# A change to a kernel

A Trainium2 kernel in raw Bass. Each change is traced through the code before it is run; then its result is given, and at the end why.

## The inputs

From the reference program:

~~~python
kernel_name = 'mk_flamingo_gated_d2_seqx_r8_8b016d'
~~~

The reference program's inputs, by name, type and shape:

~~~text
x: float32 [32, 128, 128]
ctx_1024: float32 [32, 77, 128]
g_xattn: float32 [2]
g_ffn: float32 [2]
L0_xattn_Wq: float32 [128, 512]
L0_xattn_Wk: float32 [128, 512]
L0_xattn_Wv: float32 [128, 512]
L0_xattn_Wo: float32 [512, 128]
L0_xattn_bo: float32 [128]
L0_ffn_Wr: float32 [8, 128]
L0_ffn_br: float32 [8]
L0_ffn_Wl1: float32 [8, 128, 512]
L0_ffn_bl1: float32 [8, 512]
L0_ffn_Wl2: float32 [8, 256, 128]
L0_ffn_bl2: float32 [8, 128]
L0_ffn_biases_N: float32 [8]
L1_xattn_Wq: float32 [128, 128]
L1_xattn_bq: float32 [128]
L1_xattn_Wk: float32 [128, 128]
L1_xattn_bk: float32 [128]
L1_xattn_Wv: float32 [128, 128]
L1_xattn_bv: float32 [128]
L1_xattn_Wo: float32 [128, 128]
L1_xattn_bo: float32 [128]
L1_ffn_router_w: float32 [8, 128]
L1_ffn_w1: float32 [8, 128, 256]
L1_ffn_w2: float32 [8, 256, 128]
~~~

## The kernel

This version passes the check below. Parts that the changes do not touch are left out, as marked.

~~~python
from contextlib import ExitStack
import concourse.bass as bass
from concourse import mybir
ALU = mybir.AluOpType
ACT = mybir.ActivationFunctionType
AX = mybir.AxisListType
F32 = mybir.dt.float32
F32R = mybir.dt.float32r
U32 = mybir.dt.uint32
P = 128
EPS = 1e-5
PSUM_BANK = 512
PSUM_BANKS = 8
class Lane:
    def __init__(self, name, counts, semaphore):
        self.name, self.counts, self.semaphore = name, counts, semaphore
        self.steps, self.waited = [], {}
    def wait(self, *tickets):
        for ticket in tickets:
            if ticket is not None and self.waited.get(ticket[0], 0) < ticket[1]:
                self.waited[ticket[0]] = ticket[1]
                self.steps.append(("wait", *ticket, 0))
    def run(self, emit, *tickets, signal=None, by=1):
        self.wait(*tickets)
        self.steps.append(("do", emit, signal, by))
        if signal is None:
            return None
        self.semaphore(signal)
        self.counts[signal] = self.counts.get(signal, 0) + by
        return signal, self.counts[signal]
    def play(self, eng):
        for kind, what, arg, by in self.steps:
            if kind == "wait":
                eng.wait_ge(self.semaphore(what), arg)
            else:
                ins = what(eng)
                if arg is not None:
                    ins.then_inc(self.semaphore(arg), by)
def flamingo_two_layers(nc, a, out):
    x_dram, ctx_dram = a["x"], a["ctx_1024"]
    NSEQ, SEQ, D = x_dram.shape
    _, NKEY, _ = ctx_dram.shape
    INNER0 = a["L0_xattn_Wq"].shape[1]
    NEXP, _, TWOH0 = a["L0_ffn_Wl1"].shape
    HID1 = a["L1_ffn_w1"].shape[2]
    DK0, DK1 = 64, 8
    NH0, NH1 = INNER0 // DK0, D // DK1
    GS = 4
    NG = NSEQ // GS
    GT = GS * SEQ
    GK = GS * NKEY
    CTX_ROWS = NSEQ * NKEY
    CTX_BLOCKS = (CTX_ROWS + P - 1) // P
    ROW1 = 32
    UH = 8
    assert SEQ == P and D == P and GT == PSUM_BANK and NH0 == UH and NH1 == 2 * UH
    assert TWOH0 == 4 * P and HID1 == 2 * P and NEXP == 8
    with ExitStack() as stack:
        def sbuf(name, shape, dt=F32):
            return stack.enter_context(nc.sbuf_tensor(name, shape, dt))
        semaphores = {}
        def semaphore(name):
            if name not in semaphores:
                semaphores[name] = stack.enter_context(nc.semaphore(name))
            return semaphores[name]
        counts = {}
        sync = Lane("sync", counts, semaphore)
        pe = Lane("pe", counts, semaphore)
        act = Lane("act", counts, semaphore)
        dve = Lane("dve", counts, semaphore)
        pool = Lane("pool", counts, semaphore)
        def load(lane, dst, src, name, scattered=False):
            return lane.run(lambda e: e.dma_start(dst, src, allow_slow_non_contiguous=scattered),
                            signal="in_" + name, by=16)
        x_res = sbuf("x_res", [P, NSEQ, D])
        ident = sbuf("ident", [P, P])
        iota8 = sbuf("iota8", [P, NEXP])
        gates_raw = sbuf("gates_raw", [P, 4])
        gates = sbuf("gates", [P, 4])
        minus_half = sbuf("minus_half", [P, GS])
        ctx_th = sbuf("ctx_th", [P, CTX_ROWS], F32R)
        ctx_tl = sbuf("ctx_tl", [P, CTX_ROWS], F32R)
        BLOCKS = (INNER0 // P, 1)
        wq_h = [sbuf(f"wq{l}_h", [P, BLOCKS[l], P], F32R) for l in (0, 1)]
        wq_l = [sbuf(f"wq{l}_l", [P, BLOCKS[l], P], F32R) for l in (0, 1)]
        wk_h = [sbuf(f"wk{l}_h", [P, BLOCKS[l], P], F32R) for l in (0, 1)]
        wk_l = [sbuf(f"wk{l}_l", [P, BLOCKS[l], P], F32R) for l in (0, 1)]
        wv0_h = sbuf("wv0_h", [P, INNER0], F32R)
        wv0_l = sbuf("wv0_l", [P, INNER0], F32R)
        wv1 = sbuf("wv1", [P, D])
        wo = [sbuf("wo0", [P, 4, D]), sbuf("wo1", [P, 1, D])]
        bq1 = sbuf("bq1", [P, 1])
        bk1 = sbuf("bk1", [P, 1])
        bv1 = sbuf("bv1", [NKEY, D])
        bo = [sbuf("bo0", [P, D]), sbuf("bo1", [P, D])]
        up_h = sbuf("up_h", [P, NEXP, TWOH0], F32R)
# ... lines 97 to 110 left out
        xt_l = sbuf("xt_l", [P, 2, GT], F32R)
        v0 = sbuf("v0", [NKEY, 2, NH0, DK0 + 1])
        v1 = sbuf("v1", [NKEY, 2, NH1, DK1 + 1])
        prob = sbuf("prob", [P, 2, UH, NKEY])
        prob_t = sbuf("prob_t", [NKEY, 2, UH, SEQ])
        row_max = sbuf("row_max", [P, 2, UH])
        inv_sum = sbuf("inv_sum", [P, 2, NH1])
        o_sb = sbuf("o_sb", [P, 2, INNER0])
        o_t = sbuf("o_t", [P, 2, 4, SEQ])
        scores = sbuf("scores", [P, 2, GS, NEXP])
        ranked = sbuf("ranked", [P, 2, GS, NEXP])
        top_val = sbuf("top_val", [P, 2, GS, 8])
# ... lines 123 to 126 left out
        hot_d = sbuf("hot_d", [P, 2, GS, NEXP])
        hot_s = sbuf("hot_s", [P, 2, GS, NEXP])
        lead = sbuf("lead", [P, 2, GS])
        lead_w = sbuf("lead_w", [P, 2, GS])
        ew = sbuf("ew", [P, 2, GS, 32])
        ew_t = sbuf("ew_t", [P, 2, P])
        acted = sbuf("acted", [P, 2, 2, GT])
        hidden = sbuf("hidden", [P, 2, 2, GT])
        up_raw = sbuf("up_raw", [P, 2, TWOH0])
        layer0_only = ExitStack()
        q0_t = layer0_only.enter_context(nc.sbuf_tensor("q0_t", [P, 2, 4, GT], F32))
        k0_diag = layer0_only.enter_context(nc.sbuf_tensor("k0_diag", [P, 2, 4, GS, 2, NKEY], F32))
        layer0_only.close()
        q1_t = sbuf("q1_t", [P, 2, 2, GT], F32R)
        k1_t = sbuf("k1_t", [P, 2, 2, GK], F32R)
        k1_diag = sbuf("k1_diag", [P, 2, 2, NH1, NKEY], F32R)
        banks = stack.enter_context(nc.psum_tensor("banks", [P, PSUM_BANKS, PSUM_BANK], F32))
        def past(tickets, n, *rest, first=None):
            return first if n < 0 else tickets[(n, *rest) if rest else n]
        def split_weight(lane, name, stage, hi, lo, *after):
            th = lane.run(lambda e: e.tensor_copy(hi, stage), *after, signal=name + "_hi")
            return lane.run(lambda e: e.tensor_tensor(lo, stage, hi.bitcast(F32), ALU.subtract), th,
                            signal=name + "_lo")
        raw = [view[:, i, j, :] for view in (acted, hidden) for i in (0, 1) for j in (0, 1)]
        t_ctx = []
        ctx_flat = ctx_dram.rearrange("b k d -> (b k) d")
        full_blocks = CTX_ROWS // P
        ctx_stage = q0_t[:, :, :, :].rearrange("p a b c -> p (a b c)").rearrange("p (n d) -> p n d", d=D)
        t_x = []
        xg = x_dram.rearrange("b p d -> p b d")
        t_x.append(load(sync, x_res[:, 0:GS, :], xg[:, 0:GS, :], "x0"))
        t_ctx_full = load(act, ctx_stage[:, 0:full_blocks, :],
                          ctx_flat[0:full_blocks * P, :].rearrange("(n p) d -> p n d", p=P), "ctx")
# ... lines 160 to 163 left out
        for slot, (name, src) in enumerate((("wq0", a["L0_xattn_Wq"]), ("wk0", a["L0_xattn_Wk"]),
                                            ("wv0", a["L0_xattn_Wv"]))):
            raw_w[name] = raw[slot]
            t_raw[name] = load(sync, raw_w[name], src, name)
        t_gates_x = load(sync, gates_raw[:, 0:2], a["g_xattn"].partition_broadcast(P), "g_xattn")
        t_gates_f = load(sync, gates_raw[:, 2:4], a["g_ffn"].partition_broadcast(P), "g_ffn")
        t_bo = [load(sync, bo[l][:, :], a[f"L{l}_xattn_bo"].partition_broadcast(P), f"bo{l}") for l in (0, 1)]
        t_wo = [load(sync, wo[l][:, :, :], a[f"L{l}_xattn_Wo"].rearrange("(t p) n -> p t n", p=P), f"wo{l}")
                for l in (0, 1)]
        for g in range(1, NG):
            t_x.append(load(sync, x_res[:, g * GS:(g + 1) * GS, :], xg[:, g * GS:(g + 1) * GS, :], f"x{g}"))
        for slot, name in ((3, "Wq"), (4, "Wk")):
            key = name.lower() + "1"
            raw_w[key] = raw[slot][:, 0:D]
            t_raw[key] = load(sync, raw_w[key], a[f"L1_xattn_{name}"], key)
        t_wv1 = load(sync, wv1[:, :], a["L1_xattn_Wv"], "wv1")
        t_bv1 = load(sync, bv1[:, :], a["L1_xattn_bv"].partition_broadcast(NKEY), "bv1")
        t_ident0 = pool.run(lambda e: e.memset(ident[:, :], 0.0), signal="ident")
        t_ident = pool.run(lambda e: e.affine_select(
            out=ident[:, :], in_=ident[:, :], compare_op=ALU.not_equal, fill=1.0, base=0,
            pattern=[[-1, P]], channel_multiplier=1), t_ident0, signal="ident")
        t_mhalf = pool.run(lambda e: e.memset(minus_half[:, :], -0.5), signal="constants")
        t_const = t_mhalf
        for e8 in range(NEXP):
            t_const = pool.run(lambda e, e8=e8: e.memset(iota8[:, e8:e8 + 1], float(e8)), signal="constants")
        for t in (v0[:, :, :, DK0:], v1[:, :, :, DK1:]):
            t_const = pool.run(lambda e, t=t: e.memset(t, 1.0), signal="constants")
        t_const = pool.run(lambda e: e.memset(ew[:, :, :, :], 0.0), signal="constants")
        load(sync, bq1[:, :], a["L1_xattn_bq"].rearrange("(p o) -> p o", o=1), "bqk1", scattered=True)
        t_bqk1 = load(sync, bk1[:, :], a["L1_xattn_bk"].rearrange("(p o) -> p o", o=1), "bqk1", scattered=True)
        t_db_zero = pool.run(lambda e: e.memset(down_bias[:, :, :], 0.0), signal="constants")
        t_k0_zero = pool.run(lambda e: e.memset(k0_diag[:, :, :, :, :, :], 0.0), signal="k0_zero")
        t_g0 = act.run(lambda e: e.activation(gates[:, :], gates_raw[:, :], ACT.Tanh), t_gates_x, t_gates_f,
                       signal="gates")
        t_bo_g = [pool.run(lambda e, l=l: e.tensor_scalar(bo[l][:, :], bo[l][:, :], gates[:, l:l + 1], None,
                                                          ALU.mult), t_g0, t_bo[l], signal="bo_gated")
                  for l in (0, 1)]
        GEN = (6, 7)
        gen_free = {6: None, 7: None}
        gen_turn = [0]
        def gen_bank():
            n = GEN[gen_turn[0] % 2]
            gen_turn[0] += 1
            return n, gen_free[n]
        t_ctx_t = []
        for first in range(0, CTX_BLOCKS, 4):
            n, free = gen_bank()
            last = min(first + 4, CTX_BLOCKS)
            for j in range(first, last):
                rows = min(P, CTX_ROWS - j * P)
                t = pe.run(lambda e, j=j, rows=rows, n=n, first=first: e.transpose(
                    banks[:, n, (j - first) * P:(j - first) * P + rows], ctx_stage[0:rows, j, :],
                    ident[0:rows, 0:rows]), free, t_ident, t_ctx_full, t_ctx_tail,
                    signal="ctx_transposed" if j == last - 1 else None)
            c0, c1 = first * P, min(last * P, CTX_ROWS)
            th = act.run(lambda e, n=n, c0=c0, c1=c1: e.activation(ctx_th[:, c0:c1], banks[:, n, 0:c1 - c0],
                                                                   ACT.Copy), t, signal="ctx_th")
            tl = dve.run(lambda e, n=n, c0=c0, c1=c1: e.tensor_tensor(
                ctx_tl[:, c0:c1], banks[:, n, 0:c1 - c0], ctx_th[:, c0:c1].bitcast(F32), ALU.subtract), th,
                signal="ctx_tl")
            gen_free[n] = tl
            t_ctx_t.append(tl)
        t_ctx_all_transposed = t
        def ctx_ready(row_end):
            return t_ctx_t[min((row_end - 1) // (4 * P), len(t_ctx_t) - 1)]
        t_w = {}
        for name, hi, lo, lane in (("wq0", wq_h[0], wq_l[0], pool), ("wk0", wk_h[0], wk_l[0], dve)):
            t_w[name] = split_weight(lane, name, raw_w[name].rearrange("p (a b) -> p a b", a=4),
                                     hi[:, :, :], lo[:, :, :], t_raw[name])
        t_w["wv0"] = split_weight(dve, "wv0", raw_w["wv0"], wv0_h[:, :], wv0_l[:, :], t_raw["wv0"])
        def split_layer1_attention_weights():
            for name, hi, lo in (("wq1", wq_h[1], wq_l[1]), ("wk1", wk_h[1], wk_l[1])):
                t_w[name] = split_weight(pool, name, raw_w[name], hi[:, 0, :], lo[:, 0, :], t_raw[name])
        up_raw_free = {}
        t_up = {}
        t_small = {}
        def load_experts(layer, after):
            width = TWOH0 if layer == 0 else HID1
            src_up = a["L0_ffn_Wl1"] if layer == 0 else a["L1_ffn_w1"]
            src_down = a["L0_ffn_Wl2"] if layer == 0 else a["L1_ffn_w2"]
            t_small["down", layer] = load(sync, down[layer][:, :, :, :],
                                          src_down.rearrange("e (t p) d -> p e t d", p=P), f"down{layer}")
            src_router = a["L0_ffn_Wr"] if layer == 0 else a["L1_ffn_router_w"]
            t_r = load(sync, router[layer][:, :], src_router.rearrange("n d -> d n"), f"router{layer}",
                       scattered=True)
            t_small["router", layer] = split_weight(pool, f"router{layer}", router[layer][:, :],
                                                    router_h[layer][:, :], router_l[layer][:, :], t_r)
            if layer == 0:
                load(sync, up_bias[:, :, :], a["L0_ffn_bl1"].rearrange("e (t p) -> p e t", p=P), "moe_bias",
                     scattered=True)
                for i in range(4):
                    sync.wait(t_db_zero)
                    load(sync, down_bias[32 * i:32 * i + NEXP, i, :], a["L0_ffn_bl2"], "moe_bias")
                load(sync, router_b[:, :], a["L0_ffn_br"].partition_broadcast(P), "moe_bias")
                t_small["bias"] = load(sync, select_b[:, :], a["L0_ffn_biases_N"].partition_broadcast(P),
                                       "moe_bias")
            for e8 in range(NEXP):
                slot = e8 % 2
                stage = up_raw[:, slot, 0:width]
                first_after = up_raw_free.get(slot)
                t_in = sync.run(lambda e, stage=stage, e8=e8: e.dma_start(stage, src_up[e8]), first_after,
                                *(after if e8 == 0 else ()), signal=f"in_up_slot{slot}", by=16)
                t_up[layer, e8] = split_weight(pool, "up_split", stage, up_h[:, e8, 0:width],
                                               up_l[:, e8, 0:width], t_in, *(after if e8 == 0 else ()))
                up_raw_free[slot] = t_up[layer, e8]
# ... lines 269 to 289 left out
        def normalize(g, s):
            for j in range(GS):
                b = g * GS + j
                t = dve.run(lambda e, b=b, j=j: e.tensor_scalar(
                    x_norm[:, s, j, :], x_res[:, b, :], mean_var[:, s, j, 0:1], rstd[:, s, j:j + 1],
                    ALU.subtract, ALU.mult), norm_ready[s], ln_free[s], x_ready[b], signal="ln_out")
                x_read[b] = t
            norm_ready[s] = t
        def transpose_norm(s):
            t_norm = norm_ready[s]
            n, free = gen_bank()
            for j in range(GS):
                t = pe.run(lambda e, j=j: e.transpose(banks[:, n, j * P:(j + 1) * P], x_norm[:, s, j, :],
                                                      ident[:, :]), t_norm, free, t_ident,
                           signal="ln_transposed" if j == GS - 1 else None)
            ln_free[s] = t
            t_h = act.run(lambda e: e.activation(xt_h[:, s, :], banks[:, n, :], ACT.Copy), t, xt_done[s],
                          signal="xt_h")
            t_l = dve.run(lambda e: e.tensor_tensor(xt_l[:, s, :], banks[:, n, :], xt_h[:, s, :].bitcast(F32),
                                                    ALU.subtract), t_h, xt_done[s], signal="xt_l")
            gen_free[n] = t_l
            xt_ready[s] = (t_h, t_l)
        norm_ready = {}
        ln_free = {0: None, 1: None}
        def three_pass(outp, wh, wl, xh, xl, tickets, signal):
            pe.run(lambda e: e.matmul(outp, wh, xh, start=True, stop=False), *tickets)
            pe.run(lambda e: e.matmul(outp, wl, xh, start=False, stop=False))
            return pe.run(lambda e: e.matmul(outp, wh, xl, start=False, stop=True), signal=signal)
        S_BANK = (0, 1)
        PT_BANK = (2, 3)
        O_BANK = (4, 5)
        def attention(layer, state):
            DK = (DK0, DK1)[layer]
            NH = (NH0, NH1)[layer]
            DV1 = DK + 1
            HALVES = NH // UH
            v_sb = (v0, v1)[layer]
            SCALE = float(DK) ** -0.5
            nblk_o = (4, 1)[layer]
            def heads(half):
                for slot in range(UH):
                    yield slot, UH * half + slot, slot // 4, slot % 4
            units = [(b, h) for b in range(NSEQ) for h in range(HALVES)]
            q_ready, k_ready, v_ready = {}, {}, {}
            scores_done = {}
            pv_done, prob_t_read = {}, {}
            sub_done, exp_done, pt_done, pt_copied, norm_done, ot_ready, y_done = {}, {}, {}, {}, {}, {}, {}
            ot_read, k1_copied = {}, {}
            last_unit = lambda b: b * HALVES + HALVES - 1
            slot_of = {}
            def q_block(g, blk):
                s = slot_of[g]
                n, free = gen_bank()
                old = past(scores_done, last_unit(g * GS - GS - 1) if g >= 2 else -1, first=state["q_free"])
                t = three_pass(banks[:, n, :], wq_h[layer][:, blk, :], wq_l[layer][:, blk, :],
                               xt_h[:, s, :], xt_l[:, s, :], (free, *xt_ready[s], t_w[f"wq{layer}"]), "q_proj")
                if blk == nblk_o - 1:
                    xt_done[s] = t
                if layer == 0:
                    t = act.run(lambda e: e.activation(q0_t[:, g % 2, blk, :], banks[:, n, :], ACT.Copy), t, old,
                                signal="q_t")
                else:
                    t = act.run(lambda e: e.activation(q1_t[:, g % 2, 0, :], banks[:, n, :], ACT.Identity,
                                                       bias=bq1[:, 0:1]), t, old, t_bqk1, signal="q_t")
                    t = dve.run(lambda e: e.scalar_tensor_tensor(
                        q1_t[:, g % 2, 1, :], banks[:, n, :], bq1[:, 0:1], q1_t[:, g % 2, 0, :].bitcast(F32),
                        ALU.add, ALU.subtract), t, old, t_bqk1, signal="q_tl")
                gen_free[n] = t
                q_ready[g] = t
            def k_block(g, blk):
                c0 = g * GK
                n, free = gen_bank()
                t = three_pass(banks[:, n, 0:GK], wk_h[layer][:, blk, :], wk_l[layer][:, blk, :],
                               ctx_th[:, c0:c0 + GK], ctx_tl[:, c0:c0 + GK],
                               (free, ctx_ready(c0 + GK), t_w[f"wk{layer}"]), "k_proj")
                if layer == 0:
                    old = past(scores_done, last_unit(g * GS - GS - 1) if g >= 2 else -1, first=t_k0_zero)
                    for k in (0, 1):
                        rows = slice(DK0 * k, DK0 * (k + 1))
                        t = act.run(lambda e, k=k, rows=rows: e.activation(
                            k0_diag[rows, g % 2, blk, :, k, :],
                            banks[rows, n, 0:GK].rearrange("p (j n) -> p j n", n=NKEY), ACT.Copy), t if k == 0 else None,
                            old, signal="k_t")
                else:
                    old = past(k1_copied, g * GS - GS - 1 if g >= 2 else -1, first=state["q_free"])
                    t = act.run(lambda e: e.activation(k1_t[:, g % 2, 0, :], banks[:, n, 0:GK], ACT.Identity,
                                                       bias=bk1[:, 0:1]), t, old, t_bqk1, signal="k_t")
                    t = dve.run(lambda e: e.scalar_tensor_tensor(
                        k1_t[:, g % 2, 1, :], banks[:, n, 0:GK], bk1[:, 0:1], k1_t[:, g % 2, 0, :].bitcast(F32),
                        ALU.add, ALU.subtract), t, old, t_bqk1, signal="k_tl")
                gen_free[n] = t
                k_ready[g] = t
            def spread_k(b):
                g, j = b // GS, b % GS
                for h in range(NH):
                    rows = slice(DK1 * h, DK1 * (h + 1))
                    t = sync.run(lambda e, h=h, rows=rows: e.dma_start(
                        k1_diag[rows, b % 2, :, h, :].bitcast(F32),
                        k1_t[rows, g % 2, :, j * NKEY:(j + 1) * NKEY].bitcast(F32)),
                        k_ready[g], past(scores_done, last_unit(b - 2) if b >= 2 else -1, first=state["k1_zero"]),
                        signal=f"k1_diag{b % 2}", by=16)
                k1_copied[b] = t
            def v_proj(b):
                c0 = b * NKEY
                n, free = gen_bank()
                old = past(pv_done, last_unit(b - 2) if b >= 2 else -1)
                if layer == 0:
                    t = three_pass(banks[0:NKEY, n, :], ctx_th[:, c0:c0 + NKEY], ctx_tl[:, c0:c0 + NKEY],
                                   wv0_h[:, :], wv0_l[:, :], (free, ctx_ready(c0 + NKEY), t_w["wv0"]), "v_proj")
                    t = dve.run(lambda e: e.tensor_copy(
                        v0[:, b % 2, :, 0:DK0], banks[0:NKEY, n, :].rearrange("p (h d) -> p h d", d=DK0)),
                        t, old, signal="v")
                else:
                    pe.run(lambda e: e.matmul(banks[0:NKEY, n, 0:D], ctx_th[:, c0:c0 + NKEY].bitcast(F32),
                                              wv1[:, :], start=True, stop=False), free, ctx_ready(c0 + NKEY), t_wv1)
                    t = pe.run(lambda e: e.matmul(banks[0:NKEY, n, 0:D], ctx_tl[:, c0:c0 + NKEY].bitcast(F32),
                                                  wv1[:, :], start=False, stop=True), signal="v_proj")
                    t = dve.run(lambda e: e.tensor_tensor(
                        v1[:, b % 2, :, 0:DK1], banks[0:NKEY, n, 0:D].rearrange("p (h d) -> p h d", d=DK1),
                        bv1[:, :].rearrange("p (h d) -> p h d", d=DK1), ALU.add), t, old, t_bv1, signal="v")
                gen_free[n] = t
                v_ready[b] = t
            def score(u):
                b, half = units[u]
                g, j = b // GS, b % GS
                tok = slice(j * SEQ, (j + 1) * SEQ)
                free = past(sub_done, u - 1, first=state["s_free"])
                if layer == 0:
                    for blk in range(4):
                        c0 = 2 * (blk % 2) * NKEY
                        t = pe.run(lambda e, blk=blk, c0=c0: e.matmul(
                            banks[:, S_BANK[blk // 2], c0:c0 + 2 * NKEY], q0_t[:, g % 2, blk, tok],
                            k0_diag[:, g % 2, blk, j, :, :].rearrange("p h n -> p (h n)"), start=True, stop=True),
                            q_ready[g], k_ready[g], free, signal="scores" if blk == 3 else None)
                else:
                    passes = [(0, 0, 0), (0, 1, 0), (0, 0, 1), (0, 1, 1), (1, 0, 0), (1, 0, 1)]
                    for i, (q_part, k_part, k) in enumerate(passes):
                        h0 = UH * half + 4 * k
                        t = pe.run(lambda e, q_part=q_part, k_part=k_part, k=k, h0=h0: e.matmul(
                            banks[:, S_BANK[k], 0:4 * NKEY], q1_t[:, g % 2, q_part, tok],
                            k1_diag[:, b % 2, k_part, h0:h0 + 4, :].rearrange("p h n -> p (h n)"),
                            start=(q_part, k_part) == (0, 0), stop=q_part == 1),
                            q_ready[g], k1_copied[b], free, signal="scores" if i == 5 else None)
                scores_done[u] = t
                s_view = banks[:, S_BANK[0]:S_BANK[1] + 1, 0:4 * NKEY].rearrange("p k (s n) -> p k s n", n=NKEY)
                m_view = row_max[:, u % 2, :].rearrange("p (k s) -> p k s", k=2)
                p_view = prob[:, u % 2, :, :].rearrange("p (k s) n -> p k s n", k=2)
                t = dve.run(lambda e: e.tensor_reduce(m_view, s_view, AX.X, ALU.max), t, signal="row_max")
                t = dve.run(lambda e: e.tensor_tensor(
                    p_view, s_view, m_view.unsqueeze(3).to_broadcast([P, 2, 4, NKEY]), ALU.subtract), t,
                    past(pt_done, u - 2), signal="shifted")
                sub_done[u] = t
                exp_done[u] = act.run(lambda e: e.activation(prob[:, u % 2, :, :], prob[:, u % 2, :, :], ACT.Exp,
                                                             scale=SCALE), t, signal="exp")
            def transpose_prob(u):
                for k in (0, 1):
                    for place in range(4):
                        t = pe.run(lambda e, k=k, place=place: e.transpose(
                            banks[0:NKEY, PT_BANK[k], place * SEQ:(place + 1) * SEQ],
                            prob[:, u % 2, 4 * k + place, :], ident[:, :]),
                            exp_done[u], past(pt_copied, u - 1, k, first=state["pt_free"][k]),
                            signal="prob_transposed" if place == 3 else None)
                    dst = prob_t[:, u % 2, 4 * k:4 * k + 4, :].rearrange("p s n -> p (s n)")
                    if k == 0 or (layer == 1 and u % 2 == 0):
                        pt_copied[u, k] = act.run(lambda e, dst=dst, k=k: e.activation(
                            dst, banks[0:NKEY, PT_BANK[k], :], ACT.Copy), t, past(pv_done, u - 2), signal="prob_t_act")
                    else:
                        pt_copied[u, k] = dve.run(lambda e, dst=dst, k=k: e.tensor_copy(
                            dst, banks[0:NKEY, PT_BANK[k], :]), t, past(pv_done, u - 2), signal="prob_t_dve")
                pt_done[u] = t
            def weigh_values(u):
                b, half = units[u]
                for slot, head, k, place in heads(half):
                    if layer == 0:
                        dst = banks[:, O_BANK[k], place * DV1:(place + 1) * DV1]
                        old = past(norm_done, b - 1, first=state["o_free"])
                    else:
                        dst = banks[:, O_BANK[b % 2], head * DV1:(head + 1) * DV1]
                        old = past(norm_done, b - 2, first=state["o_free"])
                    t = pe.run(lambda e, dst=dst, slot=slot, head=head: e.matmul(
                        dst, prob_t[:, u % 2, slot, :], v_sb[:, b % 2, head, :], start=True, stop=True),
                        pt_copied[u, 0], pt_copied[u, 1], v_ready[b], old,
                        signal="pv" if slot == UH - 1 else None)
                pv_done[u] = t
                if half < HALVES - 1:
                    return
                s = b % 2
                if layer == 0:
                    o_view = banks[:, O_BANK[0]:O_BANK[1] + 1, 0:4 * DV1].rearrange("p k (s d) -> p k s d", d=DV1)
                    inv = inv_sum[:, s, 0:UH].rearrange("p (k s) -> p k s", k=2)
                    dst = o_sb[:, s, :].rearrange("p (k s d) -> p k s d", k=2, d=DK)
                    t = dve.run(lambda e: e.reciprocal(inv, o_view[:, :, :, DK]), t, signal="inv_sum")
# ... lines 482 to 484 left out
                else:
# ... lines 486 to 489 left out
                    t = dve.run(lambda e: e.tensor_tensor(
                        dst, o_view[:, :, 0:DK], inv.unsqueeze(2).to_broadcast([P, NH, DK]), ALU.mult), t,
                        past(ot_read, b - 2), signal="o_norm")
                norm_done[b] = t
            def transpose_o(b):
                n, free = gen_bank()
                for blk in range(nblk_o):
                    t = pe.run(lambda e, blk=blk: e.transpose(banks[:, n, blk * P:(blk + 1) * P],
                                                              o_sb[:, b % 2, blk * P:(blk + 1) * P], ident[:, :]),
                               norm_done[b], free, signal="o_transposed" if blk == nblk_o - 1 else None)
                ot_read[b] = t
                t = act.run(lambda e: e.activation(
                    o_t[:, b % 2, 0:nblk_o, :].rearrange("p s n -> p (s n)"), banks[:, n, 0:nblk_o * P], ACT.Copy),
                    t, past(y_done, b - 2), signal="o_t")
                gen_free[n] = t
                ot_ready[b] = t
                x_ready[b] = pool.run(lambda e: e.tensor_tensor(x_res[:, b, :], x_res[:, b, :], bo[layer][:, :],
                                                                ALU.add), x_read[b], t_bo[layer], signal="x_bias")
            def project_o(b):
                n, free = gen_bank()
                for blk in range(nblk_o):
                    t = pe.run(lambda e, blk=blk: e.matmul(banks[:, n, 0:D], o_t[:, b % 2, blk, :],
                                                           wo[layer][:, blk, :], start=blk == 0,
                                                           stop=blk == nblk_o - 1),
                               ot_ready[b], free, t_wo[layer], signal="y" if blk == nblk_o - 1 else None)
                y_done[b] = t
                t = dve.run(lambda e: e.scalar_tensor_tensor(
                    x_res[:, b, :], banks[:, n, 0:D], gates[:, layer:layer + 1], x_res[:, b, :],
                    ALU.mult, ALU.add), t, x_ready[b], t_g0, signal="x_attn")
                gen_free[n] = t
                x_ready[b] = t
            def prepare(g):
                yield lambda: slot_of.__setitem__(g, layernorm_group(g))
                for blk in range(nblk_o):
                    yield lambda blk=blk: k_block(g, blk)
                    if blk == 0:
                        yield lambda: normalize(g, slot_of[g])
                    if blk == min(1, nblk_o - 1):
                        yield lambda: transpose_norm(slot_of[g])
                for blk in range(nblk_o):
                    yield lambda blk=blk: q_block(g, blk)
            def steps():
                for task in prepare(0):
                    task()
                    yield
                per = GS * HALVES
                U = len(units)
                pending = []
                if layer == 1:
                    spread_k(0)
                for u in range(U + 4):
                    if u < U:
                        b, half = units[u]
                        if u % per == 0 and b // GS + 1 < NG:
                            pending = list(prepare(b // GS + 1))
                        score(u)
                        left = per - u % per
                    if 0 <= u - 2 < U:
                        weigh_values(u - 2)
                    if u < U and half == 0:
                        v_proj(b)
                    if 0 <= u - 1 < U:
                        transpose_prob(u - 1)
                    if u < U:
                        for _ in range(-(-len(pending) // left)):
                            pending.pop(0)()
                        if layer == 1 and half == HALVES - 1 and b + 1 < NSEQ:
                            spread_k(b + 1)
                    if u - 3 >= 0 and u - 3 < U and units[u - 3][1] == HALVES - 1:
                        transpose_o(units[u - 3][0])
                    if u - 4 >= 0 and units[u - 4][1] == HALVES - 1:
                        project_o(units[u - 4][0])
                    yield
                state["q_free"] = scores_done[U - 1]
                state["s_free"] = sub_done[U - 1]
                state["pt_free"] = (pt_copied[U - 1, 0], pt_copied[U - 1, 1])
                state["o_free"] = norm_done[NSEQ - 1]
            return steps()
        UP_BANK = (0, 1, 2, 3)
        Y_BANK = (4, 5)
        def moe(layer, banks_free):
            func = (ACT.Silu, ACT.Gelu)[layer]
            up_free = {n: banks_free for n in UP_BANK}
# ... lines 573 to 577 left out
            slot_of = {}
            up_last_read = None
            t_down_done = {}
            acc_done = {}
            def route(g):
                s = slot_of[g]
                n, free = gen_bank()
                for j in range(GS):
                    th, tl = xt_h[:, s, j * P:(j + 1) * P], xt_l[:, s, j * P:(j + 1) * P]
                    t = three_pass(banks[:, n, j * NEXP:(j + 1) * NEXP], th, tl, router_h[layer][:, :],
                                   router_l[layer][:, :], (free, *xt_ready[s], t_small["router", layer]), "router")
                sc, rk = scores[:, s, :, :], ranked[:, s, :, :]
                lg = banks[:, n, 0:GS * NEXP].rearrange("p (j e) -> p j e", e=NEXP)
                old = past(acc_done, g - 2)
                if layer == 0:
                    bias3 = lambda v: v[:, :].unsqueeze(1).to_broadcast([P, GS, NEXP])
                    t = dve.run(lambda e: e.tensor_tensor(sc, lg, bias3(router_b), ALU.add), t, t_small["bias"], old,
                                signal="route")
                    gen_free[n] = t
                    t = dve.run(lambda e: e.tensor_tensor(rk, sc, bias3(select_b), ALU.add), t, signal="route")
                else:
                    t = dve.run(lambda e: e.tensor_copy(sc, lg), t, old, signal="route")
                    gen_free[n] = t
                    rk = sc
                t_rk = t
# ... lines 603 to 707 left out
            def norm(g):
                slot_of[g] = layernorm_group(g)
            def steps():
# ... lines 711 to 716 left out
                for i, (g, e8) in enumerate(order):
                    up(g, e8)
                    if i:
                        down_proj(*order[i - 1])
                        if order[i - 1][1] == NEXP - 1:
                            finish(order[i - 1][0])
                    if e8 == 1 and layer == 0:
                        down_biases(g)
                    if g + 1 < NG:
# ... lines 726 to 736 left out
            def finish(g):
                if layer == 0:
                    return
                t_out.append(sync.run(lambda e: e.dma_start(
                    out.rearrange("b p d -> p b d")[:, g * GS:(g + 1) * GS, :], x_res[:, g * GS:(g + 1) * GS, :]),
                    *[x_ready[g * GS + j] for j in range(GS)], signal="out", by=16))
            def free_tickets():
                return tuple(t for v in (*up_free.values(), *y_free.values()) for t in v), up_last_read
            return steps(), free_tickets
        t_out = []
        def drive(steps):
            for _ in steps:
                pass
        state = {"q_free": t_ctx_all_transposed, "s_free": None, "pt_free": (None, None), "o_free": None}
        def att(layer):
            drive(attention(layer, state))
            pt = state["pt_free"]
            return (state["s_free"], *pt, state["o_free"])
        load_experts(0, ())
        split_layer1_attention_weights()
        free = att(0)
        m0, m0_free = moe(0, free)
        drive(m0)
        free, up_read = m0_free()
        pe.wait(*free)
        state.update(s_free=None, pt_free=(None, None), o_free=None)
        load_experts(1, (up_read,))
        state["k1_zero"] = pool.run(lambda e: e.memset(k1_diag[:, :, :, :, :].bitcast(F32), 0.0), state["q_free"],
                                    signal="k1_zero")
        free = att(1)
        m1, m1_free = moe(1, free)
        drive(m1)
        sync.wait(t_out[-1])
        block = stack.enter_context(nc.Block())
        @block.sync
        def _(eng):
            sync.play(eng)
        @block.tensor
        def _(eng):
            pe.play(eng)
        @block.scalar
        def _(eng):
            act.play(eng)
        @block.vector
        def _(eng):
            dve.play(eng)
        @block.gpsimd
        def _(eng):
            pool.play(eng)
_INS = ["x", "ctx_1024", "g_xattn", "g_ffn",
        "L0_xattn_Wq", "L0_xattn_Wk", "L0_xattn_Wv", "L0_xattn_Wo", "L0_xattn_bo",
# ... lines 788 to 790 left out
def kernel(**inputs):
# ... lines 792 to 797 left out
    for name in _INS:
        arr = _np.ascontiguousarray(inputs[name])
        arrays[f"in_{name}_dram"] = arr
        args[name] = nc.dram_tensor(f"in_{name}_dram", arr.shape, _mybir.dt.from_np(arr.dtype),
                                    kind="ExternalInput").ap()
    shape = arrays["in_x_dram"].shape
    out = nc.dram_tensor("out_0_dram", shape, _mybir.dt.float32, kind="ExternalOutput").ap()
# ... lines 805 to 808 left out
~~~

## The check

Each version is built for the chip and then run in the instruction-level simulator with its race detector on. The run must end, and the outputs must be finite and agree with the reference within bounds. A version can fail by a data race, a semaphore race, a deadlock, NaN or inf, wrong values, a read of memory that it has not written, or a refusal by the build. The simulator fills memory that was never written with NaN and refuses most reads of bytes that still belong to an earlier tile.

## Change 1, to the kernel above

~~~diff
--- before.py
+++ after.py
@@ -75,6 +75,7 @@
         x_res = sbuf("x_res", [P, NSEQ, D])
         ident = sbuf("ident", [P, P])
         iota8 = sbuf("iota8", [P, NEXP])
+        head_mask = sbuf("head_mask", [P, 4])
         gates_raw = sbuf("gates_raw", [P, 4])
         gates = sbuf("gates", [P, 4])
         minus_half = sbuf("minus_half", [P, GS])
@@ -139,7 +140,7 @@
         layer0_only.close()
         q1_t = sbuf("q1_t", [P, 2, 2, GT], F32R)
         k1_t = sbuf("k1_t", [P, 2, 2, GK], F32R)
-        k1_diag = sbuf("k1_diag", [P, 2, 2, NH1, NKEY], F32R)
+        k1_diag = sbuf("k1_diag", [P, 2, 2, GS, 4, NKEY], F32R)
         banks = stack.enter_context(nc.psum_tensor("banks", [P, PSUM_BANKS, PSUM_BANK], F32))
         def past(tickets, n, *rest, first=None):
             return first if n < 0 else tickets[(n, *rest) if rest else n]
@@ -188,7 +189,18 @@
             t_const = pool.run(lambda e, e8=e8: e.memset(iota8[:, e8:e8 + 1], float(e8)), signal="constants")
         for t in (v0[:, :, :, DK0:], v1[:, :, :, DK1:]):
             t_const = pool.run(lambda e, t=t: e.memset(t, 1.0), signal="constants")
-        t_const = pool.run(lambda e: e.memset(ew[:, :, :, :], 0.0), signal="constants")
+        hm = head_mask[:, :]
+        t_mask = pool.run(lambda e: e.memset(hm, 1.0), signal="head_mask")
+        for i in range(4):
+            q = head_mask[ROW1 * i:ROW1 * (i + 1), :]
+            t_q = pool.run(lambda e, q=q: e.affine_select(
+                out=q, in_=q, compare_op=ALU.is_ge, fill=0.0, base=0, pattern=[[-DK1, 4]], channel_multiplier=1),
+                t_mask, signal="head_mask_part")
+            t_mask_last = pool.run(lambda e, q=q: e.affine_select(
+                out=q, in_=q, compare_op=ALU.is_ge, fill=0.0, base=DK1 - 1, pattern=[[DK1, 4]],
+                channel_multiplier=-1), t_q, signal="head_mask_part")
+        t_mask = t_mask_last
+        t_const = pool.run(lambda e: e.memset(ew[:, :, :, :], 0.0), t_mask, signal="constants")
         load(sync, bq1[:, :], a["L1_xattn_bq"].rearrange("(p o) -> p o", o=1), "bqk1", scattered=True)
         t_bqk1 = load(sync, bk1[:, :], a["L1_xattn_bk"].rearrange("(p o) -> p o", o=1), "bqk1", scattered=True)
         t_db_zero = pool.run(lambda e: e.memset(down_bias[:, :, :], 0.0), signal="constants")
@@ -334,7 +346,7 @@
             scores_done = {}
             pv_done, prob_t_read = {}, {}
             sub_done, exp_done, pt_done, pt_copied, norm_done, ot_ready, y_done = {}, {}, {}, {}, {}, {}, {}
-            ot_read, k1_copied = {}, {}
+            ot_read = {}
             last_unit = lambda b: b * HALVES + HALVES - 1
             slot_of = {}
             def q_block(g, blk):
@@ -370,25 +382,23 @@
                             k0_diag[rows, g % 2, blk, :, k, :],
                             banks[rows, n, 0:GK].rearrange("p (j n) -> p j n", n=NKEY), ACT.Copy), t if k == 0 else None,
                             old, signal="k_t")
+                    gen_free[n] = t
                 else:
-                    old = past(k1_copied, g * GS - GS - 1 if g >= 2 else -1, first=state["q_free"])
+                    old = past(k_ready, g - 2, first=state["q_free"])
                     t = act.run(lambda e: e.activation(k1_t[:, g % 2, 0, :], banks[:, n, 0:GK], ACT.Identity,
                                                        bias=bk1[:, 0:1]), t, old, t_bqk1, signal="k_t")
                     t = dve.run(lambda e: e.scalar_tensor_tensor(
                         k1_t[:, g % 2, 1, :], banks[:, n, 0:GK], bk1[:, 0:1], k1_t[:, g % 2, 0, :].bitcast(F32),
                         ALU.add, ALU.subtract), t, old, t_bqk1, signal="k_tl")
-                gen_free[n] = t
+                    gen_free[n] = t
+                    parts = k1_t[:, g % 2, :, :].bitcast(F32).rearrange("p c (j n) -> p (c j) n", n=NKEY)
+                    t = pool.run(lambda e: e.tensor_tensor(
+                        k1_diag[:, g % 2, :, :, :, :].rearrange("p c j q n -> p (c j) q n"),
+                        parts.unsqueeze(2).to_broadcast([P, 2 * GS, 4, NKEY]),
+                        head_mask[:, :].unsqueeze(1).unsqueeze(3).to_broadcast([P, 2 * GS, 4, NKEY]), ALU.mult),
+                        t, t_mask, past(scores_done, last_unit(g * GS - GS - 1) if g >= 2 else -1,
+                                        first=state["q_free"]), signal="k1_diag")
                 k_ready[g] = t
-            def spread_k(b):
-                g, j = b // GS, b % GS
-                for h in range(NH):
-                    rows = slice(DK1 * h, DK1 * (h + 1))
-                    t = sync.run(lambda e, h=h, rows=rows: e.dma_start(
-                        k1_diag[rows, b % 2, :, h, :].bitcast(F32),
-                        k1_t[rows, g % 2, :, j * NKEY:(j + 1) * NKEY].bitcast(F32)),
-                        k_ready[g], past(scores_done, last_unit(b - 2) if b >= 2 else -1, first=state["k1_zero"]),
-                        signal=f"k1_diag{b % 2}", by=16)
-                k1_copied[b] = t
             def v_proj(b):
                 c0 = b * NKEY
                 n, free = gen_bank()
@@ -422,14 +432,14 @@
                             k0_diag[:, g % 2, blk, j, :, :].rearrange("p h n -> p (h n)"), start=True, stop=True),
                             q_ready[g], k_ready[g], free, signal="scores" if blk == 3 else None)
                 else:
-                    passes = [(0, 0, 0), (0, 1, 0), (0, 0, 1), (0, 1, 1), (1, 0, 0), (1, 0, 1)]
+                    passes = [(0, 0, 0), (0, 0, 1), (0, 1, 0), (0, 1, 1), (1, 0, 0), (1, 0, 1)]
                     for i, (q_part, k_part, k) in enumerate(passes):
-                        h0 = UH * half + 4 * k
-                        t = pe.run(lambda e, q_part=q_part, k_part=k_part, k=k, h0=h0: e.matmul(
-                            banks[:, S_BANK[k], 0:4 * NKEY], q1_t[:, g % 2, q_part, tok],
-                            k1_diag[:, b % 2, k_part, h0:h0 + 4, :].rearrange("p h n -> p (h n)"),
-                            start=(q_part, k_part) == (0, 0), stop=q_part == 1),
-                            q_ready[g], k1_copied[b], free, signal="scores" if i == 5 else None)
+                        row = ROW1 * (2 * half + k)
+                        t = pe.run(lambda e, q_part=q_part, k_part=k_part, k=k, row=row: e.matmul(
+                            banks[:, S_BANK[k], 0:4 * NKEY], q1_t[row:row + ROW1, g % 2, q_part, tok],
+                            k1_diag[row:row + ROW1, g % 2, k_part, j, :, :].rearrange("p h n -> p (h n)"),
+                            start=(q_part, k_part) == (0, 0), stop=q_part == 1, tile_position=(row, 0)),
+                            q_ready[g], k_ready[g], free, signal="scores" if i == 5 else None)
                 scores_done[u] = t
                 s_view = banks[:, S_BANK[0]:S_BANK[1] + 1, 0:4 * NKEY].rearrange("p k (s n) -> p k s n", n=NKEY)
                 m_view = row_max[:, u % 2, :].rearrange("p (k s) -> p k s", k=2)
@@ -535,8 +545,6 @@
                 per = GS * HALVES
                 U = len(units)
                 pending = []
-                if layer == 1:
-                    spread_k(0)
                 for u in range(U + 4):
                     if u < U:
                         b, half = units[u]
@@ -553,8 +561,6 @@
                     if u < U:
                         for _ in range(-(-len(pending) // left)):
                             pending.pop(0)()
-                        if layer == 1 and half == HALVES - 1 and b + 1 < NSEQ:
-                            spread_k(b + 1)
                     if u - 3 >= 0 and u - 3 < U and units[u - 3][1] == HALVES - 1:
                         transpose_o(units[u - 3][0])
                     if u - 4 >= 0 and units[u - 4][1] == HALVES - 1:
@@ -761,8 +767,6 @@
         pe.wait(*free)
         state.update(s_free=None, pt_free=(None, None), o_free=None)
         load_experts(1, (up_read,))
-        state["k1_zero"] = pool.run(lambda e: e.memset(k1_diag[:, :, :, :, :].bitcast(F32), 0.0), state["q_free"],
-                                    signal="k1_zero")
         free = att(1)
         m1, m1_free = moe(1, free)
         drive(m1)
~~~

### Trace

1. The hunks, in order.
   - A new SBUF tensor `head_mask` [128, 4], 16 bytes per partition.
   - `k1_diag` becomes [P, 2, 2, GS, 4, NKEY].
   - Pool builds the mask with one memset and eight `affine_select`, on semaphores `head_mask` and `head_mask_part`. The `ew` memset then waits on `t_mask`.
   - The `k1_copied` dictionary goes.
   - In `k_block`, `gen_free[n] = t` moves into both branches. `old` for `k1_t` becomes `k_ready[g - 2]`. A Pool multiply writes `k1_diag` on semaphore `k1_diag`. `spread_k` goes.
   - `score` for layer 1 uses 32-row slices, `tile_position=(row, 0)`, a new pass order and `k_ready[g]`.
   - Both `spread_k` calls and the `k1_zero` memset go.

2. Space. The old `k1_diag` holds 2·2·16·NKEY·4 = 256·NKEY bytes, since NH1 = 16. The new one holds 2·2·4·4·NKEY·4 = 256·NKEY bytes. Only the mask's 16 bytes are added. Three semaphores leave (`k1_zero`, `k1_diag0`, `k1_diag1`) and three arrive.

3. Mask values. For each i, `q` covers partitions 32i to 32i+31. The first select keeps p − 8c ≥ 0 and the second keeps 7 − p + 8c ≥ 0, with p counted from the start of the slice. Local row 0 keeps column 0 only; row 13 keeps column 1 (13−8=5, 7−13+8=2); row 31 keeps column 3 (31−24=7, 7−31+24=0). The result is 1 exactly where p // 8 == c. This assumes the channel index starts at the operand's first partition. The Trainium skill does not say this for `affine_select`, so a small doubt stays. The quadrant-by-quadrant form fits that reading.

4. Mask ordering. Is an in-place select ahead of its predecessor? The skill's GPSIMD page says consecutive Pool instructions are no barrier between its cores, so waits matter. The memset signals `head_mask` = 1, and each first select waits on `t_mask`. The second select of quadrant i waits on `t_q`, which is `head_mask_part` ≥ 2i+1: 1, 3, 5, 7. At i = 1 the increments issued before that wait are exactly three, so value 3 needs all of them. No later increment is issued before the waiting instruction. After the loop `t_mask` is (`head_mask_part`, 8), which needs all eight. The count is unambiguous.

5. Closures. Lambdas are played at the end. `q=q` is bound; `hm` is not, but nothing printed reassigns it. In `k_block`, `parts`, `g` and `n` are locals of one call, and tickets are evaluated at the call. Every wait refers to a ticket already issued, and each lane keeps trace order, so the added Pool op cannot close a cycle.

6. Operands of the multiply. `k1_diag[:, g % 2, ...]` is [P, 2, 4, 4, NKEY]; c steps 16·NKEY and j steps 4·NKEY, so (c j) merges into 8 at step 4·NKEY. `parts` is [P, 8, NKEY], broadcast to [P, 8, 4, NKEY]. The mask becomes [P, 1, 4, 1], broadcast likewise. Three free dimensions fit the three 3-D patterns, and `shifted` already uses such a broadcast. All operands are SBUF, so Pool may touch them. F32 inputs with an F32R output is the same type mix as `split_weight` on Pool. The product of a rounded part with 1.0 is that part, and with 0.0 is zero.

7. Does removing `k1_zero` leave bytes unwritten? The multiply writes all 8·4·NKEY elements of its slot on all 128 partitions, zeros included. Slot 0 is written by g = 0 and slot 1 by g = 1, before `k_ready[g]`. No score read meets an unwritten byte.

8. The aliased region. `k1_diag` lies over storage of `q0_t` and `k0_diag`. For g = 0 and 1 the multiply waits on `state["q_free"]`, which after layer 0 is `scores_done[U - 1]`. The PE reads of the old tensors are earlier on that queue, and the skill's TensorE page says matmuls complete in program order. ACT's writes there preceded those reads by semaphore. `state["q_free"]` changes only at the end of `steps`, so layer 1 sees layer 0's value. Ordered.

9. Slot reuse. At g = 2, `k1_t` slot 0 is rewritten after `k_ready[0]`, the Pool multiply that is now its last reader. `k1_diag` slot 0 waits on `scores_done[last_unit(3)]` = unit 7, the last score of batches 0 to 3. That ticket exists, because group 2 is prepared while group 1's units run. At the last g the same formula names group g − 2. Inside one call, DVE waits on ACT and Pool waits on DVE, so both parts have landed.

10. Bank release. Layer 0 sets `gen_free[n]` after its second ACT copy, as it did before. Layer 1 sets it after the DVE op, which waited on the ACT read. Pool reads only `k1_t` and `head_mask`, so omitting the Pool ticket is right.

11. Score arithmetic. row = 32·(2·half + k): half 0 gives 0 and 32, half 1 gives 64 and 96. Head 8·half + 4k + q owns rows 64·half + 32k + 8q, inside that group. Both operands start at `row`, matching `tile_position`; the output starts at partition 0, matching column 0. K = 32 and M = 128 are within the array. For b = 5, g = 1 and j = 1: both operands use slot 1, and `tok` is columns 128 to 255.

12. PSUM accumulation. Bank 0 gets passes (0,0), (0,1), (1,0) and bank 1 gets the same. `start` is true only on (0,0) and `stop` only on (1,0). Interleaving is harmless because the groups have different banks. The PSUM page warns that different row tiles must not write one bank at the same time. Within a unit, bank 0 sees only row 64·half and bank 1 only 64·half + 32. The next unit waits on `sub_done[u]`, reached after DVE read both banks, so a different row tile never overlaps there.

13. The completion signal sits only on i = 5, in bank 1, while i = 4 finishes bank 0 on another row tile. The TensorE page states that packed matmuls end in program order and a single increment on the last is sound. `scores` therefore covers both banks.

14. Preparation. In layer 1 `nblk_o` is 1, so `k_block` runs once per group. `left` falls to 1 at the group's final unit, which empties `pending`. `k_ready` and `q_ready` exist before the next group's `score`. No printed read of `k1_copied` or `k1_zero` remains.

15. Weighing. No fault follows from the printed lines. The riskiest new access is the Pool write of `k1_diag` over layer 0's storage and older slots; it is closed by `past(scores_done, last_unit(g * GS - GS - 1) ...)` with `first=state["q_free"]`. What remains is doubt about the select's channel origin and the builder's acceptance of F32R row tiles. The forecast is a pass.

Verdict before the run: it passes the check (chance of passing: 85 in 100).

### Result

The version passed the check.

## Why change 1 passed

A near version failed with a data race:

~~~text
RaceCondition: Serialization hazard (Pool instruction with Q7 core 0 writing SBUF partitions 96-111 then Pool instruction with Q7 core 6 writing SBUF partitions 96-111): the earlier instruction is Pool instruction #27 and engine Pool is only synchronized with Pool instructions through #26 when the current instruction issues; two Q7 cores both reading, or both writing, the same 16 SBUF partitions at the same time can corrupt data and hang the Pool engine (seen on trn2 hardware). Make the Pool engine wait for the earlier instruction's completion before it issues the current one.
Earlier instruction:
[cut]
~~~

From that version to this one:

~~~diff
--- before.py
+++ after.py
@@ -201,5 +201,5 @@
                 channel_multiplier=-1), t_q, signal="head_mask_part")
         t_mask = t_mask_last
-        t_const = pool.run(lambda e: e.memset(ew[:, :, :, :], 0.0), signal="constants")
+        t_const = pool.run(lambda e: e.memset(ew[:, :, :, :], 0.0), t_mask, signal="constants")
         load(sync, bq1[:, :], a["L1_xattn_bq"].rearrange("(p o) -> p o", o=1), "bqk1", scattered=True)
         t_bqk1 = load(sync, bk1[:, :], a["L1_xattn_bk"].rearrange("(p o) -> p o", o=1), "bqk1", scattered=True)
~~~

The weakest place is the Pool memset of `ew` straight after the mask construction. It shares no bytes with `head_mask`, so a trace of buffers sees no reason for a wait.

The deciding rule comes from the message: two Q7 cores that both write the same 16 partitions at the same time are a hazard, even in different tensors. Cores are counted from the operand's start partition. The last slice, `head_mask[ROW1 * i:ROW1 * (i + 1), :]` at `i` = 3, starts at 96, so core 0 writes partitions 96-111. The memset of `ew` starts at 0, so core 6 writes them.

The near version issued that memset without a ticket and failed with exactly this core pair. The message cuts the instruction bodies, so the pair is likely the last `affine_select` and the `ew` memset; the two-version difference is only the added `t_mask`. That ticket is `head_mask_part` at 8, which needs all eight selects complete. Later Pool instructions come behind the same wait.

Inside the loop, `t_mask` (value 1) finishes the full-width memset before any select starts, and each second select waits on `t_q`. Different quadrants share no partitions.

The hazard is real on trn2; no chip run of this version is shown.

The trace in hindsight. The forecast was right, but no step named the risk that the near version exposes. Step 4 came nearest: it showed that `t_mask` becomes (`head_mask_part`, 8) and needs all eight increments. It used the missing barrier only for the mask's own bytes and never compared cores with the `ew` memset. Step 15 ranked the `k1_diag` write as riskiest.

Step 4 is false in "each first select waits on `t_mask`": `Lane.wait` skips a value already waited for, so only the select at `i` = 0 emits that wait. In-order issue carries it to the other three.

The doubts of steps 3 and 15, the channel origin and the F32R row tiles, are settled for the build and simulator by the pass. Nothing deciding was left out.

To carry over. When a change adds Pool compute instructions on operands that start at a partition other than 0, map each core to its partitions and check that the neighbouring Pool instructions with another start wait for completion, even where they touch different tensors.
